# A change to a kernel

A Trainium2 kernel in raw Bass. Each change is traced through the code before it is run; then its result is given, and at the end why.

## The inputs

From the reference program:

~~~python
kernel_name = 'mk_gnn_preln_d2_gnn_r8_9c01ce'
~~~

The reference program's inputs, by name, type and shape:

~~~text
x: float32 [12500, 128]
src: int32 [212500]
dst: int32 [212500]
edge_attr_128: float32 [212500, 128]
edge_type_8: int32 [212500]
L0_gnn_W1: float32 [128, 128]
L0_gnn_b1: float32 [128]
L0_gnn_W2: float32 [128, 128]
L0_gnn_b2: float32 [128]
L1_gnn_basis1: float32 [4, 128, 128]
L1_gnn_comp1: float32 [8, 4]
L1_gnn_root1: float32 [128, 128]
L1_gnn_bias1: float32 [128]
L1_gnn_basis2: float32 [4, 128, 128]
L1_gnn_comp2: float32 [8, 4]
L1_gnn_root2: float32 [128, 128]
L1_gnn_bias2: float32 [128]
~~~

## The kernel

This version passes the check below. Parts that the changes do not touch are left out, as marked.

~~~python
from contextlib import ExitStack, contextmanager
import numpy as np
import concourse.bass as bass
from concourse import mybir
ALU = mybir.AluOpType
ACT = mybir.ActivationFunctionType
F32 = mybir.dt.float32
BF16 = mybir.dt.bfloat16
I32 = mybir.dt.int32
I16 = mybir.dt.int16
AX_X = mybir.AxisListType.X
P = 128
F = 128
TG = 4
# ... lines 15 to 17 left out
UNROLL = 4
PEEL = 8
# ... lines 20 to 22 left out
NGA = 8
SETTLE = 32
# ... lines 25 to 30 stand in the diff
    def behind(self, n):
        return Step(self.i, self.c - n, self.unroll)
    def at(self, lag):
        return self.i * self.unroll + (self.c - lag)
    def use(self, slots, lag):
        return self.i * (self.unroll // slots) + (self.c - lag) // slots
    def slot(self, slots, lag):
        return (self.c - lag) % slots
    def live(self, lag, n, start=0):
        return not isinstance(self.i, int) or start <= self.c - lag < n
def run_steps(eng, n, tail, body, unroll=UNROLL, peel=PEEL):
    for c in range(peel):
        body(Step(0, c, unroll))
    with eng.Fori(0, (n - peel) // unroll) as i:
        for k in range(unroll):
# ... lines 46 to 59 stand in the diff
def apart(eng, s_gate):
    eng.sem_inc(s_gate, 1)
class Chain:
    def __init__(self, eng, sem):
        self.eng, self.sem, self.n = eng, sem, 0
    def __call__(self, instruction):
        instruction.then_inc(self.sem, 1)
        self.n += 1
        self.eng.wait_ge(self.sem, self.n)
class Graph:
    def __init__(self, nc, ctx, N, E):
        self.N, self.E = N, E
        self.NBLK = -(-N // P)
        self.NBX = self.NBLK + 1
        self.NG = -(-(-(-E // GE)) // (2 * UNROLL)) * (2 * UNROLL)
# ... lines 75 to 83 left out
        fits = UNITS * (self.NG - UNIT_LAG) - self.NBX
        self.NA = fits // (UNITS + 2) // UNROLL * UNROLL
        self.NTA = self.NA * TG
        self.NMAIN = self.NA * GE // UNIT
# ... lines 88 to 93 stand in the diff
        assert self.NBX <= self.NFIX <= P and self.NMAIN <= 512 and self.NA >= 16
        self.acc_dram = [nc.dram_tensor(f"acc_dram{j}", [self.NACC, F], F32).ap() for j in range(TG)]
        self.split_dram = nc.dram_tensor("split_dram", [self.NBX * P, 3 * F], BF16).ap()
# ... lines 97 to 101 left out
        def sb(name, shape, dt=F32):
            return ctx.enter_context(nc.sbuf_tensor(name, shape, dt))
        self.s_got = [nc.alloc_semaphore(f"c_got{k}") for k in range(NGA)]
        self.gate = nc.alloc_semaphore("gate")
        NBX, NT, NG = self.NBX, self.NT, self.NG
        self.xs = sb("xs", [P, NBX, F])
        self.rstd = sb("rstd", [P, NBX])
        self.shift = sb("shift", [P, NBX])
# ... lines 110 to 116 left out
        self.base = sb("base", [P, NG], I32)
# ... lines 118 to 122 left out
        self.nid_res = sb("nid_res", [P, NG])
# ... lines 124 to 132 left out
        self.ones3 = sb("ones3", [P, P], BF16)
# ... lines 134 to 146 left out
        def sb(name, shape, dt=F32):
            return ctx.enter_context(nc.sbuf_tensor(name, shape, dt))
# ... lines 149 to 172 left out
def if_own(eng, g, own_program, other_program):
    own = eng.value_load(g.ctl[0:1, 0:1], min_val=0, max_val=1)
    with eng.If(own):
        own_program()
    with eng.Else():
        other_program()
# ... lines 179 to 198 left out
def add_window(nc, dve, g, sums, window, s_pass, s_sum, entry, number, start=0):
# ... lines 200 to 202 left out
    for mask, at in ((g.mask_hi, b), (g.mask_lo, b + 1)):
        to = sums[:, bass.ds(at, 1), :].rearrange("p a r -> p (a r)")
        nc.vector.scalar_tensor_tensor(to, window, mask[:, bass.ds(entry, 1)], to, ALU.mult, ALU.add).then_inc(s_sum, 1)
def norm_stats(nc, chain, g, bn, tmp, at):
# ... lines 207 to 211 left out
    chain(nc.vector.scalar_tensor_tensor(g.rstd[:, at], g.rstd[:, at], 1.0 / F, tmp[:, at], ALU.mult, ALU.add))
    chain(nc.vector.tensor_tensor(g.shift[:, at], mean_e, mean_o, ALU.add))
def norm_scale(nc, chain, g, at):
    chain(nc.vector.reciprocal(g.rstd[:, at], g.rstd[:, at]))
# ... lines 216 to 223 stand in the diff
    LAG = 2
    PART = NCH // 3
    WIDE = (QP - 1) // 32 * 32
    PIECES = 3 if WIDE else 2
    bounds = [0, PART * CB, 2 * PART * CB, NBX]
    NTA, NMAIN, NFIX = g.NTA, g.NMAIN, g.NFIX
    DIG = 16
    LOW = 8
    SLAB = P
    slabs = [(c, min(SLAB, NTA - c)) for c in range(0, NTA, SLAB)]
    BIG = float(1 << 20)
    with ExitStack() as ctx:
        def sb(name, shape, dt=F32):
            return ctx.enter_context(nc.sbuf_tensor(name, shape, dt))
        def sem(name):
            return nc.alloc_semaphore(name)
# ... lines 240 to 246 left out
        span_b = sb("span_b", [P, 2, NG])
        first_i = sb("first_i", [P, NG], I32)
        first = first_i[:, :].bitcast(F32)
# ... lines 250 to 256 stand in the diff
        part_i = sb("part_i", [P, 1], I32)
        iota_i = sb("iota_i", [P, R], I32)
        pow2_i = sb("pow2_i", [P, 1], I32)
# ... lines 260 to 272 left out
        before = sb("before", [P, P])
# ... lines 274 to 277 left out
        end = sb("end", [P, 1])
# ... lines 279 to 306 left out
        s_iota = sem("p_iota")
# ... lines 308 to 316 left out
        s_norm = sem("p_norm")
# ... lines 318 to 323 left out
        s_split_out = [sem(f"p_split_out{k}") for k in range(NSP)]
# ... lines 325 to 329 left out
        def _(sp):
# ... lines 331 to 339 left out
            def store(c):
                k = c % NSP
                sp.wait_ge(s_part3, c + 1)
                sp.dma_start(g.split_dram[c * CB * P:(c + 1) * CB * P, :].rearrange("(b p) f -> p b f", p=P),
                             split[k][:, :, :, :].rearrange("p b k f -> p b (k f)")).then_inc(s_split_out[k], 16)
# ... lines 345 to 354 left out
            sp.dma_start(span_b[:, :, :], g.span_dram.partition_broadcast(P)).then_inc(s_span_in, 16)
# ... lines 356 to 366 stand in the diff
            pool.wait_ge(s_iota, 1)
            nc.gpsimd.affine_select(out=g.ident[:, :], in_=g.ident[:, :], compare_op=ALU.not_equal, fill=1.0,
                                    base=0, pattern=[[-1, P]], channel_multiplier=1).then_inc(s_iota, 1)
            nc.gpsimd.iota(part_i[:, :], [[0, 1]], base=0, channel_multiplier=1).then_inc(s_iota, 1)
            nc.gpsimd.iota(iota_i[:, :], [[1, R]], base=0, channel_multiplier=0).then_inc(s_iota, 1)
# ... lines 372 to 377 stand in the diff
            for k in range(2):
# ... lines 379 to 386 left out
        def _(act):
            for k in range(3):
                to = min(bounds[k + 1], NBLK - 1)
                act.dma_start(g.xs[:, bounds[k]:to, :], x_main[:, bounds[k]:to, :]).then_inc(s_x[k], 16)
            act.wait_ge(s_pads, 1)
            act.dma_start(g.xs[0:x_rest, NBLK - 1, :], x[(NBLK - 1) * P:N, :]).then_inc(s_x[2], 16)
# ... lines 393 to 396 left out
            for k in range(2):
# ... lines 398 to 400 left out
                act.dma_start(g.biasb[k][:, :], bias[k].partition_broadcast(P)).then_inc(s_weights, 16)
            def columns(turn):
                col = (g.dstcol, g.srccol, g.etcol)[turn]
                for s in range(4):
                    act.wait_ge(s_col_tr, turn * 4 + s + 1)
                    nc.scalar.activation(col[:, :].rearrange("p (q s j) -> p s j q", s=4, j=TG)[:, s],
                                         g.bank[s][:, 0:TG * QP].rearrange("p (j q) -> p j q", j=TG), ACT.Copy).then_inc(s_col, 1)
            def deviation(k):
                rstd = g.rstd[:, bounds[k]:bounds[k + 1]]
                act.wait_ge(s_norm, 2 * k + 1)
                nc.scalar.activation(rstd, rstd, ACT.Sqrt, bias=g.eps[:, 0:1]).then_inc(s_std, 1)
            def second_part(c):
                act.wait_ge(s_rest1, c + 1)
                nc.scalar.activation(split[c % NSP][:, :, 1, :], rest[c % NR][:, :, :], ACT.Copy).then_inc(s_part2, 1)
            def split_chunk(c):
                need(act, s_rest1, c - NH + 1)
                for i in range(c * CB, c * CB + CB):
                    nc.scalar.activation(h[c % NH][:, i - c * CB, :], g.xs[:, i, :], ACT.Relu,
                                         bias=g.shift[:, i:i + 1], scale=g.rstd[:, i:i + 1]).then_inc(s_h, 1)
                act.wait_ge(s_h, c * CB + CB)
                need(act, s_split_out[c % NSP], c // NSP * 16)
                nc.scalar.activation(split[c % NSP][:, :, 0, :], h[c % NH][:, :, :], ACT.Copy).then_inc(s_part1, 1)
                if c >= LAG:
                    second_part(c - LAG)
# ... lines 425 to 443 stand in the diff
                    need(pe, s_col, k * 4 + s - 3)
# ... lines 445 to 461 left out
            pe.wait_ge(s_binned, len(slabs) + 1)
# ... lines 463 to 465 left out
            pe.wait_ge(s_binned, len(slabs) + 2)
            nc.tensor.matmul(g.bank[6][:, 0:P], hist_b, before[:, :], start=True, stop=True)
            nc.tensor.matmul(ends, upto[:, :], hist[:, :], start=True, stop=True).then_inc(s_counted, 1)
            pe.wait_ge(s_binned, len(slabs) + 3)
            nc.tensor.matmul(g.bank[7][:, 0:NMAIN], g.ones3[:, :], ended, start=True, stop=True).then_inc(s_counted, 1)
        @block.vector
        def _(dve):
            chain = Chain(dve, s_chain)
            v = nc.vector
            v.memset(g.xs[:, NBLK - 1:NBX, :], 0.0).then_inc(s_pads, 1)
# ... lines 476 to 481 left out
            def to_floats(k):
                if k == 0:
                    dve.wait_ge(s_parts, 1)
                dve.wait_ge(s_ids[k], 16 * PIECES)
                if k == 1:
                    v.tensor_copy(g.src16[0:QP, 0:EQ].bitcast(I16), ids[k]).then_inc(s_parts, 1)
                    dve.wait_ge(s_parts, 2)
                v.tensor_copy(idf[k], ids[k]).then_inc(s_idf, 1)
            def group_spans():
                by_group = [ap.rearrange("q (s e) -> q s e", s=4) for ap in (idf[0], idt.bitcast(F32))]
                dve.wait_ge(s_idf, 1)
                v.tensor_reduce(span[:, 0, :], by_group[0], AX_X, ALU.min).then_inc(s_span, 1)
                chain(v.scalar_tensor_tensor(by_group[1], by_group[0], float(PAD_DST), by_group[0], ALU.is_lt, ALU.mult))
                v.tensor_reduce(span[:, 1, :], by_group[1], AX_X, ALU.max).then_inc(s_span, 1)
# ... lines 496 to 501 left out
            def moments(k):
                dve.wait_ge(s_x[k], 32 if k == 2 else 16)
                for b in range(bounds[k], bounds[k + 1]):
                    v.bn_stats(bn[:, b, :], g.xs[:, b, :]).then_inc(s_bn, 1)
            def variance(k):
                dve.wait_ge(s_bn, bounds[k + 1])
                norm_stats(nc, chain, g, bn, bn_tmp, slice(bounds[k], bounds[k + 1]))
                v.engine_nop().then_inc(s_norm, 1)
            def scales(k):
                dve.wait_ge(s_std, k + 1)
                norm_scale(nc, chain, g, slice(bounds[k], bounds[k + 1]))
                v.engine_nop().then_inc(s_norm, 1)
            def third_part(c):
                dve.wait_ge(s_part2, c + 1)
                v.tensor_tensor(split[c % NSP][:, :, 2, :], rest[c % NR][:, :, :], split[c % NSP][:, :, 1, :],
                                ALU.subtract).then_inc(s_part3, 1)
            def split_chunks(c0, c1):
                for c in range(c0, c1):
                    need(dve, s_part3, c - NR + 1)
                    dve.wait_ge(s_part1, c + 1)
                    v.tensor_tensor(rest[c % NR][:, :, :], h[c % NH][:, :, :], split[c % NSP][:, :, 0, :],
                                    ALU.subtract).then_inc(s_rest1, 1)
# ... lines 524 to 530 stand in the diff
                chain(v.tensor_copy(first, first_i[:, :]))
                chain(v.tensor_scalar(g.trash_row[:, :], g.part[:, :], float(g.TRASH + 1), None, ALU.add))
# ... lines 533 to 548 left out
            def bin_masks():
                chain(v.tensor_scalar(hist_b.bitcast(I32), bin_i[:, :], 3, None, ALU.arith_shift_right))
                chain(v.tensor_copy(bin_hi[:, :], hist_b.bitcast(I32)))
                chain(v.tensor_scalar(hist_b.bitcast(I32), bin_i[:, :], LOW - 1, None, ALU.bitwise_and))
                chain(v.tensor_copy(bin_lo[:, :], hist_b.bitcast(I32)))
                chain(v.tensor_scalar(agree[:, :], bin_hi[:, 0:DIG // 2 * LOW], part_f[:, 0:1], None, ALU.is_equal))
                chain(v.tensor_scalar(agree_hi[:, :], bin_hi[:, :], part_f[:, 1:2], None, ALU.is_equal))
            def bin_picks():
                for b in range(LOW):
                    chain(v.scalar_tensor_tensor(pick[:, b * P:(b + 1) * P], bin_lo[:, :], float(b), agree_hi[:, :], ALU.is_equal, ALU.mult))
                v.engine_nop().then_inc(s_binned, 1)
# ... lines 560 to 578 left out
            def count_slabs(n0, n1):
                for n in range(n0, min(n1, len(slabs))):
                    c0, count = slabs[n]
                    need(dve, s_counted, n - 1)
                    for to, size, digit in ((one_hi[n % 2], DIG, digits[0]), (one_lo[n % 2], LOW, digits[1])):
                        ins = v.tensor_tensor(to[:, 0:count * size].rearrange("p (c d) -> p c d", d=size),
                                              g.iota_c[:, 0:size, 0].unsqueeze(1).to_broadcast([P, count, size]),
                                              digit[:, c0:c0 + count].unsqueeze(2).to_broadcast([P, count, size]), ALU.is_equal)
                    ins.then_inc(s_binned, 1)
            def bin_sums():
                dve.wait_ge(s_counted, len(slabs))
                chain(v.tensor_tensor(by_bin[:, :], g.bank[5][:, 0:DIG // 2 * LOW], agree[:, :], ALU.mult))
                chain(v.tensor_reduce(sums8[:, :], by_bin[:, :].rearrange("p (i b) -> p b i", b=LOW), AX_X, ALU.add))
            def histogram():
                dve.wait_ge(s_counted, len(slabs) + 1)
                chain(v.tensor_copy(hist[:, :], g.bank[5][:, 64:65]))
                v.tensor_copy(hist_b, hist[:, :].to_broadcast([P, P])).then_inc(s_binned, 1)
            def unit_ends():
                dve.wait_ge(s_counted, len(slabs) + 2)
                chain(v.tensor_copy(end[:, :], g.bank[5][:, 65:66]))
                v.tensor_scalar(ended, so.unit_row[:, 0:NMAIN], end[:, 0:1], None, ALU.is_ge).then_inc(s_binned, 1)
# ... lines 600 to 614 left out
            def main_units():
                dve.wait_ge(s_counted, len(slabs) + 3)
                chain(v.tensor_copy(so.unit_blk[:, 0:NMAIN], g.bank[7][:, 0:NMAIN]))
                chain(v.tensor_scalar(so.unit_off[:, 0:NMAIN], g.bank[7][:, 0:NMAIN], -float(P), None, ALU.mult))
            def duplicates():
                chain(v.tensor_scalar(pow2_i[:, :], g.part[:, :], -float(1 << 23), 190.0 * (1 << 23), ALU.mult, ALU.add))
                chain(v.tensor_copy(g.pow2[:, :].bitcast(I32), pow2_i[:, :]))
                chain(v.tensor_scalar(g.dup_above[:, :], pow2_i[:, :].bitcast(F32), 2.5, None, ALU.mult))
                v.memset(g.cnt[:, :, :], 0.0)
                v.memset(g.zero16[:, :], 0.0)
                v.memset(g.ones3[:, :], 1.0)
                chain(v.memset(g.bias3[:, :], 0.0))
                chain(v.memset(g.coef[0:2, :], 1.0))
                chain(v.memset(g.coef[0:1, :], float(P)))
# ... lines 629 to 636 stand in the diff
            def group_blocks():
                chain(v.tensor_scalar(g.blk[:, :], g.base[:, :], 7, None, ALU.arith_shift_right))
                chain(v.tensor_scalar(off_i[:, :], g.base[:, :], P - 1, None, ALU.bitwise_and))
                chain(v.tensor_copy(blk_f[:, :], g.blk[:, :]))
# ... lines 641 to 649 stand in the diff
                chain(v.tensor_scalar(blk_f[:, :], blk_f[:, :], float(P), g.part[:, 0:1], ALU.mult, ALU.add))
                chain(v.scalar_tensor_tensor(g.nid_res[:, :], g.mask_lo[:, :], float(P), blk_f[:, :], ALU.mult, ALU.add))
                chain(v.tensor_copy(g.ctl[:, :], fits[:, :]))
# ... lines 653 to 685 left out
            split_chunks(6, 8)
            count_slabs(0, 2)
            split_chunks(8, 9)
# ... lines 689 to 735 stand in the diff
    NTO = 4
    NU = 4
    HALF = TG // 2
    with ExitStack() as ctx:
        def sb(name, shape, dt=F32):
            return ctx.enter_context(nc.sbuf_tensor(name, shape, dt))
        def sem(name):
            return nc.alloc_semaphore(name)
        edges = [sb(f"edges{k}", [P, TG, F]) for k in range(NE)]
        rows = [sb(f"rows{k}", [2, GE], BF16) for k in range(NE)]
# ... lines 746 to 751 stand in the diff
        log1p = [sb(f"log1p{k}", [F, GE]) for k in range(2)]
# ... lines 753 to 765 left out
        idx = [sb(f"idx{k}", [P, TG], I32) for k in range(NTO)]
        bank_t, bank_e, bank_h = g.bank[0], g.bank[2], (g.bank[4], g.bank[5])
        bank_z, bank_r = (g.bank[1], g.bank[3]), g.bank[3]
        bank_c, bank_s = g.bank[5:7], g.bank[7]
# ... lines 770 to 775 stand in the diff
        s_unit = [sem(f"f_unit{k}") for k in range(NU)]
# ... lines 777 to 807 left out
        def _(sp):
# ... lines 809 to 826 left out
            def load_window(s):
                k = s.slot(NE, 2)
                need(sp, s_pass, s.at(NE + 1))
                first = sp.value_load(g.base[0:1, bass.ds(s.at(2), 1)], min_val=0, max_val=g.NROWS)
                sp.dma_start(win[k][:, :], g.split_dram[bass.ds(first, P), :]).then_inc(s_win[k], 16)
# ... lines 832 to 837 stand in the diff
                        load_edges(s, s.slot(NE, 0))
                        load_low(s, s.slot(NE, 0))
                    if s.live(2, NA):
                        load_window(s)
# ... lines 842 to 849 stand in the diff
                    if s.live(0, NG, start):
# ... lines 851 to 862 left out
                    if s.live(2, NG, start):
                        if windows.own:
                            load_window(s)
                        else:
                            k = s.slot(NE, 2)
                            with windows.passes(sp) as w:
                                sp.wait_ge(s_hot, windows.number(s.at(2), w) + 1)
                                first = sp.value_load(g.base[0:1, bass.ds(windows.entry(s.at(2), w), 1)], min_val=0, max_val=g.NROWS)
                                sp.dma_start(win[k][:, :], g.split_dram[bass.ds(first, P), :]).then_inc(s_win[k], 16)
# ... lines 872 to 881 left out
                run_span(sp, start, NG - UNROLL, UNROLL + 4, step, peel)
            def own_program():
# ... lines 884 to 889 stand in the diff
                adding(Windows(g, False), 0, PEEL)
            if_own(sp, g, own_program, other_program)
        @block.tensor
        def _(pe):
# ... lines 894 to 913 left out
            def spread(s, windows, two_banks):
# ... lines 915 to 919 left out
                with windows.passes(pe) as w:
                    q = windows.number(s.at(2), w)
                    pe.wait_ge(s_hot, q + 1)
                    pe.wait_ge(s_win[s.slot(NE, 2)], windows.number(s.use(NE, 2), w) * 16 + 16)
# ... lines 924 to 957 left out
            def adding(windows, start, peel):
# ... lines 959 to 992 left out
            def own_program():
# ... lines 994 to 997 left out
        def _(act):
            def edges_turned(s):
                need(act, s_tr, s.at(0) + 1)
                need(act, s_z, s.at(1))
                nc.scalar.activation(edges_t[s.slot(2, 0)][:, :], bank_t[:, :], ACT.Copy).then_inc(s_trc, 1)
            def magnitude(s, two_banks):
# ... lines 1004 to 1006 left out
                nc.scalar.activation(t[:, :], bank_z[s.slot(2, 1) if two_banks else 0][:, :], ACT.Abs, bias=g.b1c[:, 0:1]).then_inc(s_abs, 1)
            def exponent(s):
                t = log1p[s.slot(2, 1)]
                need(act, s_abs, s.at(1) + 1)
                nc.scalar.activation(t[:, :], t[:, :], ACT.Exp, scale=-1.0).then_inc(s_exp, 1)
            def logarithm(s):
                t = log1p[s.slot(2, 1)]
                need(act, s_exp, s.at(1) + 1)
                nc.scalar.activation(t[:, :], t[:, :], ACT.Ln, bias=1.0).then_inc(s_ln, 1)
            def copy_factor(s):
# ... lines 1017 to 1022 stand in the diff
                        edges_turned(s)
                    if s.live(1, NA):
                        magnitude(s, True)
                        exponent(s)
                        logarithm(s)
                    if s.live(2, NA):
                        need(act, s_sc[s.slot(NTO, 2)], s.use(NTO, 2) * (16 * TG))
# ... lines 1030 to 1036 stand in the diff
                    if s.live(0, NG, start):
                        edges_turned(s)
# ... lines 1039 to 1054 left out
                run_span(act, start, NG, 4, step, peel)
            def own_program():
# ... lines 1057 to 1063 stand in the diff
            for k in range(2):
                v.tensor_copy(msg[k][:, :, F:F + 1], g.pow2[:, 0:1].unsqueeze(1).to_broadcast([P, TG, 1]))
# ... lines 1066 to 1085 left out
                v.scalar_tensor_tensor(soft[k][:, :], bank_z[k if two_banks else 0][:, :], g.neg_b1[:, 0:1],
                                       log1p[k][:, :], ALU.max, ALU.add).then_inc(s_soft, 1)
# ... lines 1088 to 1093 stand in the diff
                        need(dve, s_h, s.at(2))
                        need(dve, s_ec, s.at(3) + 1)
# ... lines 1096 to 1101 left out
                    if s.live(2, NA):
                        need(dve, s_rank, s.at(2) + 1)
                        v.tensor_tensor(chosen[:, :, :], one_hot[s.slot(2, 2)][:, :, :],
                                        ranks.unsqueeze(2).to_broadcast([P, NBX, TG]), ALU.mult).then_inc(s_sel, 1)
# ... lines 1106 to 1114 left out
                    if s.live(2, NA):
                        need(dve, s_sel, s.at(2) * 2 + 1)
                        v.tensor_reduce(place[:, :], chosen[:, :, :].rearrange("p c j -> p j c"), AX_X, ALU.add).then_inc(s_sel, 1)
                        need(dve, s_totc, s.at(2) + 1)
# ... lines 1119 to 1125 stand in the diff
                    need(dve, s_red, b.at(lag) + 1)
                at = dve.value_load(so.unit_blk[0:1, bass.ds(b.at(lag) * UNITS + m, 1)], min_val=0, max_val=NBX - 1)
                to = g.xs[:, bass.ds(at, 1), :].rearrange("p a f -> p (a f)")
                need(dve, s_added, b.at(lag) * UNITS + m)
                v.tensor_tensor(to, to, reduced[m], ALU.add).then_inc(s_added, 1)
            def adding(windows, start, peel):
                def step(s):
# ... lines 1133 to 1161 left out
                    if s.live(4, NG, start):
# ... lines 1163 to 1165 left out
                        v.tensor_scalar(dup[:, :].unsqueeze(2), total[k][:, :, F:F + 1], g.dup_above[:, 0:1],
                                        g.trash_row[:, 0:1], ALU.is_gt, ALU.mult).then_inc(s_dup, 1)
# ... lines 1168 to 1181 left out
                    if s.live(2, NG, start) and not windows.own:
# ... lines 1183 to 1185 left out
                        with windows.passes(dve) as w:
# ... lines 1187 to 1189 left out
                            v.tensor_scalar(local[:, :], g.dstcol[:, four], g.base_f[:, bass.ds(w, 1)], None,
                                            ALU.subtract).then_inc(s_local, 1)
# ... lines 1192 to 1208 left out
                    dve.wait_ge(s_added, g.NU)
# ... lines 1210 to 1216 stand in the diff
                def step(s):
                    k = s.slot(NTO, 0)
                    need(pool, s_msg, s.at(0) + 1)
                    apart(pool, g.gate)
                    need(pool, s_idx, s.at(0) + 1)
                    for j in range(TG):
                        apart(pool, g.gate)
                        pool.indirect_dma_start(g.msg_dram[:, :], bass.IndirectOffsetOnAxis(ap=idx[k][:, j:j + 1], axis=0),
                                                total[k][:, j, :], None).then_inc(s_sc[k], 16)
                run_span(pool, 0, NA, 0, step)
            def adding(start):
                pool.wait_ge(so.s_cleared, 16 * TG * g.NCLEAR)
                def step(s):
                    k = s.slot(NTO, 0)
                    need(pool, s_idx, s.at(0) + 1)
                    for j in range(TG):
                        need(pool, s_sc[j], s.at(0) * 16)
                        apart(pool, g.gate)
                        pool.indirect_dma_start(g.acc_dram[j][:, :], bass.IndirectOffsetOnAxis(ap=idx[k][:, j:j + 1], axis=0),
                                                total[k][:, j, 0:F], None, compute_op=ALU.add).then_inc(s_sc[j], 16)
                run_span(pool, start, NG, 0, step)
            def own_program():
# ... lines 1239 to 1243 left out
def make_table(nc, g, hacc):
# ... lines 1245 to 1247 left out
    with ExitStack() as ctx:
        def sb(name, shape, dt=F32):
            return ctx.enter_context(nc.sbuf_tensor(f"{name}_0", shape, dt))
        def sem(name):
            return nc.alloc_semaphore(f"{name}_0")
# ... lines 1253 to 1267 left out
        rstd = [sb(f"trstd{k}", [P, 1]) for k in range(2)]
        shift = [sb(f"tshift{k}", [P, 1]) for k in range(2)]
# ... lines 1270 to 1284 left out
        def blocks(eng, body, last=ML):
# ... lines 1286 to 1292 left out
        def _(act):
            def step(s):
                if s.live(HL, NBLK):
# ... lines 1296 to 1298 left out
                    nc.scalar.activation(h[k][:, :], one(g.xs, s.at(HL)), ACT.Relu, bias=shift[k][:, 0:1],
                                         scale=rstd[k][:, 0:1]).then_inc(s_h, 1)
                if s.live(1, NBLK):
                    need(act, s_var, s.at(1) + 1)
                    nc.scalar.activation(rstd[s.slot(2, 1)][:, :], norm[s.slot(2, 1)][:, 1:2], ACT.Sqrt,
                                         bias=g.eps[:, 0:1]).then_inc(s_std, 1)
# ... lines 1305 to 1371 left out
            def step(s):
                if s.live(0, NBLK):
                    need(pool, s_added, s.at(3))
                    for j in range(TG // 2, TG):
                        pool.dma_start(sums[s.slot(4, 0)][:, j, :], g.acc_dram[j][bass.ds(s.at(0) * P, P), :]).then_inc(s_sums2[s.slot(4, 0)], 16)
# ... lines 1377 to 1380 left out
            def step(s):
                if s.live(0, NBLK):
                    need(sp, s_added, s.at(3))
                    for j in range(TG // 2):
                        sp.dma_start(sums[s.slot(4, 0)][:, j, :], g.acc_dram[j][bass.ds(s.at(0) * P, P), :]).then_inc(s_sums[s.slot(4, 0)], 16)
                if s.live(SL, NBLK):
                    k = s.slot(NST, SL)
                    need(sp, s_right, s.at(SL) + 1)
                    sp.dma_start(table[bass.ds(s.at(SL), 1)].rearrange("a p c -> (a p) c"), made[k][:, :]).then_inc(s_out[k], 16)
# ... lines 1390 to 1392 left out
def convolve(nc, g, hacc, which, out):
    NG = g.NG
# ... lines 1395 to 1403 left out
    with ExitStack() as ctx:
        def sb(name, shape, dt=F32):
            return ctx.enter_context(nc.sbuf_tensor(f"{name}_{which}", shape, dt))
        def sem(name):
            return nc.alloc_semaphore(f"{name}_{which}")
# ... lines 1409 to 1483 left out
                    def step(now):
                        if now.live(0, NG):
                            load_low(now)
                        if block_step(now, OUT0):
                            store_table(now.use(4, OUT0), now.slot(8, OUT0) // 4, None)
# ... lines 1489 to 1527 left out
            def step(s):
                k = s.slot(NGA, 0)
                need(pool, s_idx, s.at(0) + 1)
                for j in range(TG):
                    apart(pool, g.gate)
                    pool.indirect_dma_start(got[k][:, j, :], None, g.table_dram[which][:, :],
                                            bass.IndirectOffsetOnAxis(ap=idx[k][:, j:j + 1], axis=0)).then_inc(s_got[k], 16)
            run_steps(pool, NG, 0, step, LONG, HEAD)
        @block.tensor
        def _(pe):
# ... lines 1538 to 1583 left out
            def finish():
                def body(t, k, used):
                    turn(t)
                    multiply(t)
# ... lines 1588 to 1593 left out
        def _(act):
# ... lines 1595 to 1605 left out
            def program(windows, settled=False):
                share_lag = 2 if windows.own else 3
                def step(now):
# ... lines 1609 to 1612 left out
                    if s.live(share_lag, NG):
# ... lines 1614 to 1618 left out
                        with windows.passes(act) as w:
                            act.wait_ge(s_node, windows.number(s.at(share_lag), w) + 1)
                            for j in range(TG):
                                ins = nc.scalar.activation(share[k][:, j, :], to_node[k][:, :, j], ACT.Copy,
                                                           scale=g.etcol[:, bass.ds(s.at(share_lag) * TG + j, 1)])
# ... lines 1624 to 1632 left out
            def finish():
# ... lines 1634 to 1638 left out
                def body(t, k, used):
                    rectify(t)
                    copy_turned(t)
                    copy_right(t, k, used)
# ... lines 1643 to 1765 left out
~~~

## The check

Each version is built for the chip and then run in the instruction-level simulator with its race detector on. The run must end, and the outputs must be finite and agree with the reference within bounds. A version can fail by a data race, a semaphore race, a deadlock, NaN or inf, wrong values, a read of memory that it has not written, or a refusal by the build. The simulator fills memory that was never written with NaN and refuses most reads of bytes that still belong to an earlier tile.

## Change 1, to the kernel above

~~~diff
--- before.py
+++ after.py
@@ -25,6 +25,8 @@
 UNIT = 2 * P
 UNITS = 4
 UNIT_LAG = 10
+CB = 3
+CHUNK_STEPS = 8
 class Step:
     def __init__(self, i, c, unroll=UNROLL):
         self.i, self.c, self.unroll = i, c, unroll
@@ -46,14 +48,16 @@
             body(Step(i, peel + k, unroll))
     for c in range(n, n + tail):
         body(Step(0, c, unroll))
-def run_span(eng, start, end, tail, body, peel=PEEL):
+def run_span(eng, start, end, tail, body, peel=PEEL, unroll=UNROLL):
     for c in range(start, start + peel):
-        body(Step(0, c))
-    with eng.Fori(0, (end - start - peel) // UNROLL) as i:
-        for k in range(UNROLL):
-            body(Step(i, start + peel + k))
+        body(Step(0, c, unroll))
+    turns = (end - start - peel) // unroll
+    if turns:
+        with eng.Fori(0, turns) as i:
+            for k in range(unroll):
+                body(Step(i, start + peel + k, unroll))
     for c in range(end, end + tail):
-        body(Step(0, c))
+        body(Step(0, c, unroll))
 def need(eng, sem, value):
     if not isinstance(value, int) or value > 0:
         eng.wait_ge(sem, value)
@@ -88,6 +92,11 @@
         self.CLEAR = -(-(self.NBLK + 2) // (self.NA // TG)) * P
         self.NCLEAR = -(-(self.NROWS + 2 * P) // self.CLEAR)
         self.NACC = self.NCLEAR * self.CLEAR
+        self.NCH = self.NBX // CB
+        self.NEARLY = max(self.NCH // 3, self.NCH - TG * self.NCLEAR // CHUNK_STEPS)
+        self.NLATE = self.NCH - self.NEARLY
+        self.NLS = self.NLATE * CHUNK_STEPS
+        assert 2 * CHUNK_STEPS <= self.NLS <= TG * self.NCLEAR
         self.NSET = self.NG - self.NA - UNIT_LAG
         self.NU = UNITS * self.NSET
         self.NFIX = self.NU - self.NMAIN
@@ -216,8 +225,7 @@
     chain(nc.vector.scalar_tensor_tensor(g.shift[:, at], g.shift[:, at], -0.5, g.rstd[:, at], ALU.mult, ALU.mult))
 def prepare(nc, g, so, x, src, dst, edge_type, W1, b1, W2, b2, basis, comp, root, bias):
     N, E, NG, NBLK, NBX, QP, EQ = g.N, g.E, g.NG, g.NBLK, g.NBX, g.QP, g.EQ
-    CB = 3
-    NCH = NBX // CB
+    NCH, NEARLY = g.NCH, g.NEARLY
     NSP = 4
     NH = 4
     NR = 3
@@ -250,7 +258,8 @@
         off_f = sb("off_f", [P, NG])
         blk_f = sb("blk_f", [P, NG])
         off_i = sb("off_i", [P, NG], I32)
-        widest = sb("widest", [P, 1])
+        widest = sb("widest", [P, 2])
+        ready_i = g.nid_res[:, :].bitcast(I32)
         fits = sb("fits", [P, 2])
         done_i = sb("done_i", [P, NG], I32)
         done_f = done_i[:, :].bitcast(F32)
@@ -356,11 +365,11 @@
             for c in range(PART):
                 store(c)
             store_rows()
-            for c in range(PART, NCH):
+            for c in range(PART, NEARLY):
                 store(c)
             sp.wait_ge(s_rows, 12 * 16)
             for k in range(NSP):
-                sp.wait_ge(s_split_out[k], 16 * len(range(k, NCH, NSP)))
+                sp.wait_ge(s_split_out[k], 16 * len(range(k, NEARLY, NSP)))
         @block.gpsimd
         def _(pool):
             nc.gpsimd.memset(g.ident[:, :], 0.0).then_inc(s_iota, 1)
@@ -372,6 +381,8 @@
             nc.gpsimd.iota(first_i[:, :], [[P, NG]], base=0, channel_multiplier=0).then_inc(s_iota, 1)
             nc.gpsimd.iota(done_i[:, :], [[1, NG // 4], [0, 4]], base=1 - SETTLE // 4, channel_multiplier=0).then_inc(s_iota, 1)
             nc.gpsimd.iota(bin_i[:, :], [[1, P]], base=0, channel_multiplier=0).then_inc(s_iota, 1)
+            nc.gpsimd.iota(ready_i, [[CB * P, NG // CHUNK_STEPS], [0, CHUNK_STEPS]], base=(CB * NEARLY - 1) * P - 1,
+                           channel_multiplier=0).then_inc(s_iota, 1)
             nc.gpsimd.iota(so.unit_row[:, 0:NMAIN], [[UNIT, NMAIN]], base=0, channel_multiplier=0).then_inc(s_iota, 1)
             pool.wait_ge(s_weights, 16 * 12)
             chain = Chain(pool, s_wrel)
@@ -425,19 +436,20 @@
             columns(0)
             deviation(0)
             columns(1)
-            for k in range(3):
-                act.wait_ge(s_norm, 2 * k + 2)
-                for c in range(bounds[k] // CB, bounds[k + 1] // CB):
-                    split_chunk(c)
-                    if c == 2 * PART + 3:
-                        columns(2)
-                    if k < 2 and c == bounds[k + 1] // CB - 3:
-                        deviation(k + 1)
-            for c in range(NCH - LAG, NCH):
+            act.wait_ge(s_norm, 2)
+            for c in range(NEARLY):
+                if c == PART:
+                    act.wait_ge(s_norm, 4)
+                split_chunk(c)
+                if c == PART - 3:
+                    deviation(1)
+            for c in range(NEARLY - LAG, NEARLY):
                 second_part(c)
+            columns(2)
+            deviation(2)
         @block.tensor
         def _(pe):
-            pe.wait_ge(s_iota, 8)
+            pe.wait_ge(s_iota, 9)
             def turn_ids(k):
                 pe.wait_ge(s_idf, k + 1)
                 for s in range(4):
@@ -524,7 +536,7 @@
                     if c >= LAG:
                         third_part(c - LAG)
             def constants():
-                dve.wait_ge(s_iota, 8)
+                dve.wait_ge(s_iota, 9)
                 chain(v.tensor_copy(g.part[:, :], part_i[:, :]))
                 chain(v.tensor_copy(g.iota_c[:, :, :], bin_i[:, :].unsqueeze(2).to_broadcast([P, P, TG])))
                 chain(v.tensor_copy(g.iota_r[:, :], iota_i[:, :]))
@@ -629,8 +641,12 @@
             def group_bases():
                 dve.wait_ge(s_span_in, 16)
                 chain(v.tensor_tensor(off_f[:, :], span_b[:, 1, :], span_b[:, 0, :], ALU.subtract))
-                chain(v.reduce_max(widest[:, :], off_f[:, :], AX_X))
-                chain(v.tensor_scalar(fits[:, 0:1], widest[:, :], float(P), None, ALU.is_lt))
+                chain(v.reduce_max(widest[:, 0:1], off_f[:, :], AX_X))
+                chain(v.tensor_copy(off_f[:, :], ready_i))
+                chain(v.tensor_tensor(off_f[:, :], span_b[:, 0, :], off_f[:, :], ALU.subtract))
+                chain(v.reduce_max(widest[:, 1:2], off_f[:, :], AX_X))
+                chain(v.tensor_scalar(fits[:, 0:1], widest[:, 0:1], float(P), None, ALU.is_lt))
+                chain(v.tensor_scalar(fits[:, 0:1], widest[:, 1:2], 0.0, fits[:, 0:1], ALU.is_le, ALU.mult))
                 chain(v.tensor_tensor(g.base_f[:, :], span_b[:, 0, :], first, ALU.subtract))
                 chain(v.scalar_tensor_tensor(g.base_f[:, :], g.base_f[:, :], fits[:, 0:1], first, ALU.mult, ALU.add))
                 chain(v.tensor_copy(g.base[:, :], g.base_f[:, :]))
@@ -641,9 +657,9 @@
                 chain(v.tensor_copy(off_f[:, :], off_i[:, :]))
                 chain(v.tensor_copy(done_f, done_i[:, :]))
                 chain(v.tensor_tensor(done_f, done_f, blk_f[:, :], ALU.subtract))
-                chain(v.reduce_max(widest[:, :], done_f, AX_X))
+                chain(v.reduce_max(widest[:, 0:1], done_f, AX_X))
             def group_masks():
-                chain(v.tensor_scalar(fits[:, 1:2], widest[:, :], 0.0, fits[:, 0:1], ALU.is_le, ALU.mult))
+                chain(v.tensor_scalar(fits[:, 1:2], widest[:, 0:1], 0.0, fits[:, 0:1], ALU.is_le, ALU.mult))
                 chain(v.tensor_scalar(g.mask_hi[:, :], off_f[:, :], g.part[:, 0:1], None, ALU.is_le))
                 chain(v.tensor_scalar(g.mask_lo[:, :], g.mask_hi[:, :], -1.0, 1.0, ALU.mult, ALU.add))
                 chain(v.tensor_scalar(g.neg_nid[:, :], g.base_f[:, :], g.part[:, 0:1], -1.0, ALU.add, ALU.mult))
@@ -689,47 +705,30 @@
             bin_constants()
             split_chunks(9, PART)
             scales(1)
-            split_chunks(PART, PART + 1)
+            split_chunks(PART, NEARLY)
             count_slabs(2, 4)
-            split_chunks(PART + 1, PART + 2)
+            for c in range(NEARLY - LAG, NEARLY):
+                third_part(c)
+            bin_masks()
+            count_slabs(4, 6)
+            to_floats(2)
+            count_slabs(6, len(slabs))
             moments(2)
-            split_chunks(PART + 2, PART + 3)
+            bin_sums()
+            bin_picks()
             variance(2)
-            bin_masks()
-            split_chunks(PART + 3, PART + 4)
-            count_slabs(4, 6)
-            split_chunks(PART + 4, PART + 5)
-            count_slabs(6, len(slabs))
-            split_chunks(PART + 5, PART + 6)
-            to_floats(2)
-            bin_sums()
-            split_chunks(PART + 6, PART + 7)
-            bin_picks()
-            split_chunks(PART + 7, PART + 8)
-            duplicates()
-            split_chunks(PART + 8, PART + 9)
             group_bases()
-            split_chunks(PART + 9, 2 * PART)
             scales(2)
-            split_chunks(2 * PART, 2 * PART + 1)
             histogram()
-            split_chunks(2 * PART + 1, 2 * PART + 2)
             group_blocks()
             unit_ends()
-            split_chunks(2 * PART + 2, 2 * PART + 4)
+            duplicates()
             group_masks()
-            split_chunks(2 * PART + 4, 2 * PART + 5)
             fix_units()
-            split_chunks(2 * PART + 5, 2 * PART + 6)
             wanted()
             main_units()
-            split_chunks(2 * PART + 6, 2 * PART + 7)
             same_partition()
-            split_chunks(2 * PART + 7, 2 * PART + 9)
             biases()
-            split_chunks(2 * PART + 9, NCH)
-            for c in range(NCH - LAG, NCH):
-                third_part(c)
 def filter_layer(nc, g, so, edge_attr, src):
     N, E, NG, NA, NBX = g.N, g.E, g.NG, g.NA, g.NBX
     NE = 4
@@ -746,6 +745,10 @@
         low = [sb(f"low{k}", [P, 2, GE], BF16) for k in range(NE)]
         unit = [sb(f"unit{k}", [P, UNITS, UNIT // P, F + 1]) for k in range(NU)]
         unit_hot = [sb(f"unit_hot{k}", [P, UNITS, UNIT // P, P]) for k in range(2)]
+        pieces = [unit[k][:, :, :, :].rearrange("p m k f -> p (m k f)") for k in range(3)]
+        chunk_h = pieces[0][:, 0:CB * F].rearrange("p (b f) -> p b f", f=F)
+        chunk_rest = pieces[1][:, 0:CB * F].rearrange("p (b f) -> p b f", f=F)
+        chunk_split = pieces[2].bitcast(BF16)[:, 0:CB * 3 * F].rearrange("p (b k f) -> p b k f", k=3, f=F)
         place = sb("place", [P, TG])
         win = [sb(f"win{k}", [P, 3 * F], BF16) for k in range(NE)]
         edges_t = [sb(f"edges_t{k}", [F, GE]) for k in range(2)]
@@ -770,6 +773,9 @@
         counts = bank_s[:, 0:R]
         reduced = [bank_r[:, m * P:(m + 1) * P] for m in range(UNITS)]
         ranks = g.bank[6][:, 0:NBX]
+        s_chunk_act = sem("f_chunk_act")
+        s_chunk_dve = sem("f_chunk_dve")
+        s_chunk_out = sem("f_chunk_out")
         s_one = sem("f_one")
         s_rank = sem("f_rank")
         s_sel = sem("f_sel")
@@ -832,6 +838,11 @@
             def clear(chunk, j):
                 sp.dma_start(g.acc_dram[j][bass.ds(chunk * g.CLEAR, g.CLEAR), :].rearrange("(p r) f -> p (r f)", p=P),
                              so.zeros[:, :]).then_inc(so.s_cleared, 16)
+            def store_chunk(m):
+                sp.wait_ge(s_chunk_dve, m * 2 + 2)
+                apart(sp, g.gate)
+                sp.dma_start(g.split_dram[bass.ds((m + g.NEARLY) * (CB * P), CB * P), :].rearrange("(b p) f -> p b f", p=P),
+                             chunk_split.rearrange("p b k f -> p b (k f)")).then_inc(s_chunk_out, 16)
             def plain():
                 def step(s):
                     if s.live(0, NA):
@@ -842,8 +853,18 @@
                 def clearing_step(s):
                     step(s)
                     clear(s.use(TG, 0), s.slot(TG, 0))
-                run_span(sp, 0, TG * g.NCLEAR, 0, clearing_step)
-                run_span(sp, TG * g.NCLEAR, NA, 2, step, 2 * UNROLL)
+                def chunk_step(s):
+                    m = s.use(CHUNK_STEPS, 0)
+                    if s.slot(CHUNK_STEPS, 0) == 2:
+                        need(sp, s_chunk_out, m * 16)
+                        apart(sp, g.gate)
+                    clearing_step(s)
+                    if s.slot(CHUNK_STEPS, 0) == 6:
+                        store_chunk(m)
+                run_span(sp, 0, g.NLS, 0, chunk_step, CHUNK_STEPS, CHUNK_STEPS)
+                sp.wait_ge(s_chunk_out, g.NLATE * 16)
+                run_span(sp, g.NLS, TG * g.NCLEAR, 0, clearing_step, 0)
+                run_span(sp, TG * g.NCLEAR, NA, 2, step, min(2 * UNROLL, NA - TG * g.NCLEAR))
             def adding(windows, start, peel):
                 def step(s):
                     b = s.behind(start)
@@ -884,6 +905,9 @@
                 plain()
                 adding(Windows(g, True), NA, 16)
             def other_program():
+                with sp.Fori(0, g.NLATE) as m:
+                    store_chunk(m)
+                    sp.wait_ge(s_chunk_out, m * 16 + 16)
                 with sp.Fori(0, g.NCLEAR) as i:
                     for j in range(TG):
                         clear(i, j)
@@ -1017,6 +1041,21 @@
                 need(act, s_e, s.at(2) + 1)
                 need(act, s_msg, s.at(3))
                 nc.scalar.activation(factor[s.slot(2, 2)][:, :], bank_e[:, :], ACT.Copy).then_inc(s_ec, 1)
+            def chunk_first(m):
+                for b in range(CB):
+                    at = (m + g.NEARLY) * CB + b
+                    if b == 0:
+                        need(act, s_chunk_dve, m * 2)
+                        apart(act, g.gate)
+                    nc.scalar.activation(chunk_h[:, b, :], g.xs[:, bass.ds(at, 1), :].rearrange("p a f -> p (a f)"), ACT.Relu,
+                                         bias=g.shift[:, bass.ds(at, 1)], scale=g.rstd[:, bass.ds(at, 1)]).then_inc(s_chunk_act, 1)
+                need(act, s_chunk_out, m * 16)
+                apart(act, g.gate)
+                act.wait_ge(s_chunk_act, m * (CB + 2) + CB)
+                nc.scalar.activation(chunk_split[:, :, 0, :], chunk_h[:, :, :], ACT.Copy).then_inc(s_chunk_act, 1)
+            def chunk_second(m):
+                act.wait_ge(s_chunk_dve, m * 2 + 1)
+                nc.scalar.activation(chunk_split[:, :, 1, :], chunk_rest[:, :, :], ACT.Copy).then_inc(s_chunk_act, 1)
             def plain():
                 def step(s):
                     if s.live(0, NA):
@@ -1030,7 +1069,14 @@
                         nc.scalar.activation(total[s.slot(NTO, 2)][:, :, F:F + 1],
                                              g.srccol[:, bass.ds(s.at(2) * TG, TG)].unsqueeze(2), ACT.Copy).then_inc(s_totc, 1)
                         copy_factor(s)
-                run_span(act, 0, NA, 4, step)
+                def chunk_step(s):
+                    step(s)
+                    if s.slot(CHUNK_STEPS, 0) == 0:
+                        chunk_first(s.use(CHUNK_STEPS, 0))
+                    if s.slot(CHUNK_STEPS, 0) == 2:
+                        chunk_second(s.use(CHUNK_STEPS, 0))
+                run_span(act, 0, g.NLS, 0, chunk_step, CHUNK_STEPS, CHUNK_STEPS)
+                run_span(act, g.NLS, NA, 4, step, 0)
             def adding(windows, start, peel):
                 def step(s):
                     b = s.behind(start)
@@ -1057,7 +1103,12 @@
                 plain()
                 adding(Windows(g, True), NA, 16)
             nc.scalar.preload_act_table_set("natural_log_exp_and_others")
-            if_own(act, g, own_program, lambda: adding(Windows(g, False), 0, PEEL))
+            def other_program():
+                with act.Fori(0, g.NLATE) as m:
+                    chunk_first(m)
+                    chunk_second(m)
+                adding(Windows(g, False), 0, PEEL)
+            if_own(act, g, own_program, other_program)
         @block.vector
         def _(dve):
             v = nc.vector
@@ -1088,6 +1139,15 @@
             def message(s, to, lag, bank):
                 v.tensor_tensor(to[:, :, 0:F], bank[:, :].rearrange("p (j f) -> p j f", j=TG),
                                 factor[s.slot(2, lag)][:, :].rearrange("p (j f) -> p j f", j=TG), ALU.mult).then_inc(s_msg, 1)
+            def chunk_remainder(m):
+                need(dve, s_chunk_dve, m * 2)
+                apart(dve, g.gate)
+                dve.wait_ge(s_chunk_act, m * (CB + 2) + CB + 1)
+                v.tensor_tensor(chunk_rest[:, :, :], chunk_h[:, :, :], chunk_split[:, :, 0, :], ALU.subtract).then_inc(s_chunk_dve, 1)
+            def chunk_third(m):
+                dve.wait_ge(s_chunk_act, m * (CB + 2) + CB + 2)
+                v.tensor_tensor(chunk_split[:, :, 2, :], chunk_rest[:, :, :], chunk_split[:, :, 1, :],
+                                ALU.subtract).then_inc(s_chunk_dve, 1)
             def plain():
                 def step(s):
                     if s.live(3, NA):
@@ -1119,7 +1179,14 @@
                         need(dve, s_sel, s.at(2) * 2 + 2)
                         v.tensor_tensor(idx[s.slot(NTO, 2)][:, :], place[:, :], so.within[:, bass.ds(s.at(2) * TG, TG)],
                                         ALU.add).then_inc(s_idx, 1)
-                run_span(dve, 0, NA, 4, step)
+                def chunk_step(s):
+                    step(s)
+                    if s.slot(CHUNK_STEPS, 0) == 1:
+                        chunk_remainder(s.use(CHUNK_STEPS, 0))
+                    if s.slot(CHUNK_STEPS, 0) == 3:
+                        chunk_third(s.use(CHUNK_STEPS, 0))
+                run_span(dve, 0, g.NLS, 0, chunk_step, CHUNK_STEPS, CHUNK_STEPS)
+                run_span(dve, g.NLS, NA, 4, step, 0)
             def add_unit(b, m):
                 lag = UNIT_LAG + 3
                 if m == 0:
@@ -1210,7 +1277,12 @@
             def own_program():
                 plain()
                 adding(Windows(g, True), NA, 16)
-            if_own(dve, g, own_program, lambda: adding(Windows(g, False), 0, PEEL))
+            def other_program():
+                with dve.Fori(0, g.NLATE) as m:
+                    chunk_remainder(m)
+                    chunk_third(m)
+                adding(Windows(g, False), 0, PEEL)
+            if_own(dve, g, own_program, other_program)
         @block.gpsimd
         def _(pool):
             def plain():
~~~

### Trace

1. The hunks in order.
 - Constants `CB = 3` and `CHUNK_STEPS = 8` become global.
 - `run_span` takes `unroll` and skips an empty `Fori`.
 - `Graph` gains `NCH`, `NEARLY`, `NLATE`, `NLS`.
 - `prepare`: `widest` grows to [P, 2], and `ready_i` aliases `g.nid_res`.
 - SP stores chunks 0..NEARLY-1 only.
 - Pool adds one iota on `s_iota`; PE and DVE now wait for 9.
 - ACT splits NEARLY chunks, then runs `columns(2)` and `deviation(2)`.
 - `group_bases` adds the readiness test into `fits`.
 - The DVE order of `prepare` is rewritten, `duplicates()` included.
 - `filter_layer`: chunk views over `unit[0..2]`, semaphores `f_chunk_*`, and chunk stages on SP, ACT and DVE in both programs.

2. `run_span` with the new defaults. `run_span(act, g.NLS, NA, 4, step, 0)` starts at c = NLS with no peel and covers NA-NLS steps in turns of 4. NLS is a multiple of 8 and NA of 4, so nothing is dropped. With start NLS, unroll 4 and no peel, `use(slots, lag)` is i*(4//slots) + (c-lag)//slots, exact for slot counts dividing 4. With unroll 8, `use(4, lag)` is i*2 + (c-lag)//4, also exact. Closed.

3. SP timing against the windows: is a window read before its chunk is stored? Chunk m is stored at c = 8m+6. At c = 8m+2, `need(sp, s_chunk_out, m * 16)` comes before `load_window` for group 8m. For m = 0, groups 0..7 are read at c = 2..9, with only the early chunks stored. `ready_i` there is (3*NEARLY-1)*128 - 1, so an accepted base has last row at most 3*NEARLY*128 - 2. Group 8 is read at c = 10, after the wait for 16, and its limit is 384 higher. At the end, `sp.wait_ge(s_chunk_out, g.NLATE * 16)` precedes c = NLS. The windows are covered.

4. Chunk semaphore counts. ACT increments `s_chunk_act` 3 times for ReLU, once for part 0 and once for part 1, which is CB+2 = 5 per chunk. DVE waits for 5m+4 and 5m+5, and ACT's own wait is 5m+3. DVE increments `s_chunk_dve` twice; SP waits for 2m+2. Before overwriting `chunk_split`, ACT needs `s_chunk_out` at 16m. For m = 0: ACT 3, 4; DVE 1; ACT 5; DVE 2; SP stores, out 16. For m = 1: ACT needs dve 2 and out 16, then reaches 8, 9, and so on. No cycle arises here: step c = 8m on ACT depends on the SP store at 8m-2.

5. Views and sizes. One `unit` piece is 4*2*129 = 1032 fp32 per partition. `chunk_h` needs 384 of them. `chunk_split` needs 1152 bf16 out of 2064. All lie inside. `apart` only increments a gate semaphore and adds no wait.

6. `ready_i` aliases `g.nid_res`. Pool writes it before `s_iota` reaches 9, and `constants` waits for 9. It is read in `group_bases`; `nid_res` is written later, in the block after `group_bases` that ends with `g.ctl`. The order holds on DVE, with chain waits. `tensor_copy(off_f, ready_i)` converts int32 to fp32 on values below 2^24. Fine.

7. ACT in `prepare`. `deviation(1)` at c = PART-3 waits for `s_norm` 3, from `variance(1)`, and chunk PART, where NEARLY exceeds PART, waits for 4, from `scales(1)`. `scales(2)` on DVE waits for `s_std` 3, which needs `deviation(2)` after `columns(2)`. `columns(2)` needs PE to turn the ids, which follows `to_floats(2)`, and that now sits before `scales(2)`. PE's guard `need(pe, s_col, k * 4 + s - 3)` asks at most 8 for k = 2, given by columns 0 and 1. The third parts for the last LAG chunks run after ACT's `second_part`. No cycle on the printed lines. Whether NEARLY can exceed 2*PART depends on N and E.

8. The moved DVE calls: which of their products does another engine consume? `bin_picks` gives `s_binned` len+1, `histogram` len+2, and `unit_ends` len+3 through
 `v.tensor_scalar(ended, ...).then_inc(s_binned, 1)`.
 PE then does
 `pe.wait_ge(s_binned, len(slabs) + 3)` and `nc.tensor.matmul(g.bank[7][:, 0:NMAIN], g.ones3[:, :], ended, ...)`.
 The stationary operand is `g.ones3`. Its write is `v.memset(g.ones3[:, :], 1.0)`, in `duplicates()`.

9. Old place of that write: `duplicates()` stood after `bin_picks()` and before `group_bases()`, several calls ahead of `unit_ends()`. The memset itself carries no increment, but chained instructions after it completed before `unit_ends` signalled. New order: `histogram()`, `group_blocks()`, `unit_ends()`, `duplicates()`, `group_masks()`. The memset is now issued after the very increment that releases PE.

10. Does something else hold PE back? Its last wait is for len+3. Increments of `s_binned` are one per slab (len), then one each from `bin_picks`, `histogram` and `unit_ends`; these match PE's three waits in turn, so `unit_ends` supplies the last. Does DVE hold its memset until the matmul is done? `s_counted` at len+3 is waited for only in `main_units()`, four calls later. `duplicates()` starts with three chained operations on `pow2_i`, `g.pow2` and `dup_above`, then memsets `cnt`, `zero16` and `ones3`; none waits on PE. The Trainium skill's overview says engines run in parallel and synchronise only through semaphores, so the read and the write have no order in either direction.

11. Consequence. PE probably reads `ones3` while it is still unwritten, because five DVE instructions come before its memset. `bank[7]` then feeds `unit_blk` and `unit_off`. Another schedule could overlap the two accesses. No other printed line writes `ones3`.

12. Remaining moves. `wanted`, `same_partition` and `fix_units` have bodies left out. `main_units` still waits for len+3. `biases` keeps its place after `duplicates`. In `other_program`, SP, ACT and DVE run NLATE chunks with the counts of step 4, and SP waits for each output.

13. Forecast: the late-chunk handshake holds together, but moving `duplicates()` past `unit_ends()` leaves the DVE memset of `g.ones3` and the PE matmul's read of it unordered on every schedule. The likely NaN read of the unwritten matrix is the same fault seen by timing, and depends on schedule. A data race is expected as the report, with NaN or an unwritten read as the alternative.

Verdict before the run: it fails with a data race (chance of passing: 4 in 100).

### Result

The version read memory that it had not written, or went out of bounds.

~~~text
RuntimeError: Attempt to read data for sbuf tensor ones3 (id: 31) accessed memory that's uninitialized
~~~

## Trying a fix

Steps 8 to 11 found this fault. The uninitialised tensor the message names, `ones3`, is the stationary operand of the PE matmul into `g.bank[7]`; `unit_ends()` releases it at `len(slabs) + 3`, ahead of the memset in `duplicates()`. The repair has to put that write before the release.

~~~diff
--- before.py
+++ after.py
@@ -718,4 +718,5 @@
             bin_picks()
             variance(2)
+            duplicates()
             group_bases()
             scales(2)
@@ -723,5 +724,4 @@
             group_blocks()
             unit_ends()
-            duplicates()
             group_masks()
             fix_units()
~~~

The memset of `g.ones3` again comes before `group_bases()`, and chained instructions with waits stand between it and the increment of `unit_ends()`, as in the passing kernel. No semaphore count or memory size changes, and the call still follows `bin_picks()`, so left-out aliases are likely safe. The remaining risk is a second fault in the late-chunk stages of `filter_layer`, which the run may not have reached; steps 3 to 5 found their counts and sizes sound. Chance of passing: 82 in 100.

The patched version passed the check.

The pass confirms that the write of `g.ones3` now precedes PE's read, and that no second fault in the late-chunk stages stops this check; nothing was run on a chip. The patch cures the fault and keeps all that change 1 set out to do except this one place in the order. A call directly before `unit_ends()` would give the same order but was not run. That left-out aliases are safe was a guess in the forecast.

## Why change 1 failed

The deciding rule is a read before its write with no wait between. The order comes from the code and the uninitialized state from the message. Before the change, waited-for chained instructions behind the memset preceded the increment in `unit_ends()`.

The Trainium skill's "Trainium Architecture — The Big Picture" says engines synchronise only through semaphores. A chip can therefore be harmed too: where the matmul starts before the memset has written `ones3`, it takes stale weights, and `unit_blk` and `unit_off` can come out wrong (not run).

The trace in hindsight. Steps 8 to 11 reach the real cause; step 13 chose the wrong kind of failure. It ranked "A data race is expected as the report, with NaN or an unwritten read as the alternative". It assumed without checking that the detector would report the missing order before the matmul's read was checked.

Step 11 had counted five DVE instructions before the memset, and three of them are each followed by a wait. PE has one matmul to start. The simulator refuses this matmul's read of unwritten memory, so that read stops the run before the racing write exists.

The handshake counts in steps 3, 4 and 7 hold, and the patched version passed with them unchanged.

To carry over. When a call is moved within one engine's sequence, list every buffer that it initialises and check that each write is still complete before an increment that another engine waits for ahead of its first read. If the buffer's first write now follows that increment by several instructions, the unwritten read is likely to be reported rather than the race.
